# Rescheduling the zeroing of the second accumulator and the item-picking work inside the first graph layer's step loops

A Trainium2 kernel in raw Bass, reviewed for correctness before it was run.

## The reference

~~~python
import numpy as np
import jax
import jax.numpy as jnp
def _softmax(x, axis=-1):
    return jax.nn.softmax(x, axis=axis)
def _gelu(x):
    return jax.nn.gelu(x, approximate=True)
def _silu(x):
    return jax.nn.silu(x)
def _sigmoid(x):
    return jax.nn.sigmoid(x)
def _layernorm(x, axis=-1, eps=1e-05):
    m = jnp.mean(x, axis=axis, keepdims=True)
    v = jnp.var(x, axis=axis, keepdims=True)
    return (x - m) / jnp.sqrt(v + eps)
def _scatter_add(tgt, idx, src, axis=0):
    return tgt.at[idx].add(src)
def _segment_sum(src, seg, n):
    return jax.ops.segment_sum(src, seg, n)
kernel_name = 'mk_rec_standalone_d1_rec_r8_fffba0'
def setup_inputs(seed: int=0):
    np.random.seed(seed)
    _w = jnp.asarray
    def _rec_inputs():
        import jax
        import jax.numpy as jnp
        _rk = jax.random.key(seed)
        r_items = jnp.stack([jax.random.randint(jax.random.fold_in(jax.random.fold_in(_rk, 1), 0), (1024,), 76, 99919, jnp.int32), jax.random.randint(jax.random.fold_in(jax.random.fold_in(_rk, 1), 1), (1024,), 55, 99454, jnp.int32), jax.random.randint(jax.random.fold_in(jax.random.fold_in(_rk, 1), 2), (1024,), 29, 99986, jnp.int32), jax.random.randint(jax.random.fold_in(jax.random.fold_in(_rk, 1), 3), (1024,), 67, 99935, jnp.int32), jax.random.randint(jax.random.fold_in(jax.random.fold_in(_rk, 1), 4), (1024,), 209, 99887, jnp.int32), jax.random.randint(jax.random.fold_in(jax.random.fold_in(_rk, 1), 5), (1024,), 176, 99942, jnp.int32), jax.random.randint(jax.random.fold_in(jax.random.fold_in(_rk, 1), 6), (1024,), 1, 99939, jnp.int32), jax.random.randint(jax.random.fold_in(jax.random.fold_in(_rk, 1), 7), (1024,), 31, 99945, jnp.int32), jax.random.randint(jax.random.fold_in(jax.random.fold_in(_rk, 1), 8), (1024,), 95, 99951, jnp.int32), jax.random.randint(jax.random.fold_in(jax.random.fold_in(_rk, 1), 9), (1024,), 13, 12482, jnp.int32), jax.random.randint(jax.random.fold_in(jax.random.fold_in(_rk, 1), 10), (1024,), 70, 99701, jnp.int32), jax.random.randint(jax.random.fold_in(jax.random.fold_in(_rk, 1), 11), (1024,), 146, 99964, jnp.int32), jax.random.randint(jax.random.fold_in(jax.random.fold_in(_rk, 1), 12), (1024,), 39, 12467, jnp.int32), jax.random.randint(jax.random.fold_in(jax.random.fold_in(_rk, 1), 13), (1024,), 6, 99887, jnp.int32), jax.random.randint(jax.random.fold_in(jax.random.fold_in(_rk, 1), 14), (1024,), 323, 99835, jnp.int32), jax.random.randint(jax.random.fold_in(jax.random.fold_in(_rk, 1), 15), (1024,), 131, 99917, jnp.int32), jax.random.randint(jax.random.fold_in(jax.random.fold_in(_rk, 1), 16), (1024,), 28, 99865, jnp.int32), jax.random.randint(jax.random.fold_in(jax.random.fold_in(_rk, 1), 17), (1024,), 20, 99962, jnp.int32), jax.random.randint(jax.random.fold_in(jax.random.fold_in(_rk, 1), 18), (1024,), 86, 99873, jnp.int32), jax.random.randint(jax.random.fold_in(jax.random.fold_in(_rk, 1), 19), (1024,), 18, 12488, jnp.int32), jax.random.randint(jax.random.fold_in(jax.random.fold_in(_rk, 1), 20), (1024,), 17, 99987, jnp.int32), jax.random.randint(jax.random.fold_in(jax.random.fold_in(_rk, 1), 21), (1024,), 231, 99946, jnp.int32), jax.random.randint(jax.random.fold_in(jax.random.fold_in(_rk, 1), 22), (1024,), 264, 99913, jnp.int32), jax.random.randint(jax.random.fold_in(jax.random.fold_in(_rk, 1), 23), (1024,), 32, 99861, jnp.int32), jax.random.randint(jax.random.fold_in(jax.random.fold_in(_rk, 1), 24), (1024,), 78, 99953, jnp.int32), jax.random.randint(jax.random.fold_in(jax.random.fold_in(_rk, 1), 25), (1024,), 90, 12459, jnp.int32), jax.random.randint(jax.random.fold_in(jax.random.fold_in(_rk, 1), 26), (1024,), 98, 99911, jnp.int32), jax.random.randint(jax.random.fold_in(jax.random.fold_in(_rk, 1), 27), (1024,), 104, 99805, jnp.int32), jax.random.randint(jax.random.fold_in(jax.random.fold_in(_rk, 1), 28), (1024,), 71, 99870, jnp.int32), jax.random.randint(jax.random.fold_in(jax.random.fold_in(_rk, 1), 29), (1024,), 185, 99594, jnp.int32), jax.random.randint(jax.random.fold_in(jax.random.fold_in(_rk, 1), 30), (1024,), 394, 99938, jnp.int32), jax.random.randint(jax.random.fold_in(jax.random.fold_in(_rk, 1), 31), (1024,), 116, 99794, jnp.int32), jax.random.randint(jax.random.fold_in(jax.random.fold_in(_rk, 1), 32), (1024,), 100, 99954, jnp.int32), jax.random.randint(jax.random.fold_in(jax.random.fold_in(_rk, 1), 33), (1024,), 17, 99946, jnp.int32), jax.random.randint(jax.random.fold_in(jax.random.fold_in(_rk, 1), 34), (1024,), 46, 99945, jnp.int32), jax.random.randint(jax.random.fold_in(jax.random.fold_in(_rk, 1), 35), (1024,), 19, 99949, jnp.int32), jax.random.randint(jax.random.fold_in(jax.random.fold_in(_rk, 1), 36), (1024,), 148, 99807, jnp.int32), jax.random.randint(jax.random.fold_in(jax.random.fold_in(_rk, 1), 37), (1024,), 64, 99906, jnp.int32), jax.random.randint(jax.random.fold_in(jax.random.fold_in(_rk, 1), 38), (1024,), 53, 99948, jnp.int32), jax.random.randint(jax.random.fold_in(jax.random.fold_in(_rk, 1), 39), (1024,), 14, 99978, jnp.int32), jax.random.randint(jax.random.fold_in(jax.random.fold_in(_rk, 1), 40), (1024,), 88, 99969, jnp.int32), jax.random.randint(jax.random.fold_in(jax.random.fold_in(_rk, 1), 41), (1024,), 1, 99884, jnp.int32), jax.random.randint(jax.random.fold_in(jax.random.fold_in(_rk, 1), 42), (1024,), 79, 99847, jnp.int32), jax.random.randint(jax.random.fold_in(jax.random.fold_in(_rk, 1), 43), (1024,), 45, 99942, jnp.int32), jax.random.randint(jax.random.fold_in(jax.random.fold_in(_rk, 1), 44), (1024,), 5, 12484, jnp.int32), jax.random.randint(jax.random.fold_in(jax.random.fold_in(_rk, 1), 45), (1024,), 213, 99855, jnp.int32), jax.random.randint(jax.random.fold_in(jax.random.fold_in(_rk, 1), 46), (1024,), 142, 99809, jnp.int32), jax.random.randint(jax.random.fold_in(jax.random.fold_in(_rk, 1), 47), (1024,), 62, 99821, jnp.int32), jax.random.randint(jax.random.fold_in(jax.random.fold_in(_rk, 1), 48), (1024,), 3, 99964, jnp.int32), jax.random.randint(jax.random.fold_in(jax.random.fold_in(_rk, 1), 49), (1024,), 82, 99919, jnp.int32)], axis=1)
        r_inputs = jnp.stack([jax.random.randint(jax.random.fold_in(jax.random.fold_in(_rk, 2), 0), (1024,), 55, 99965, jnp.int32), jax.random.randint(jax.random.fold_in(jax.random.fold_in(_rk, 2), 1), (1024,), 48, 12493, jnp.int32), jax.random.randint(jax.random.fold_in(jax.random.fold_in(_rk, 2), 2), (1024,), 149, 99818, jnp.int32), jax.random.randint(jax.random.fold_in(jax.random.fold_in(_rk, 2), 3), (1024,), 64, 99943, jnp.int32), jax.random.randint(jax.random.fold_in(jax.random.fold_in(_rk, 2), 4), (1024,), 83, 99948, jnp.int32), jax.random.randint(jax.random.fold_in(jax.random.fold_in(_rk, 2), 5), (1024,), 54, 99999, jnp.int32), jax.random.randint(jax.random.fold_in(jax.random.fold_in(_rk, 2), 6), (1024,), 215, 99939, jnp.int32), jax.random.randint(jax.random.fold_in(jax.random.fold_in(_rk, 2), 7), (1024,), 95, 99911, jnp.int32), jax.random.randint(jax.random.fold_in(jax.random.fold_in(_rk, 2), 8), (1024,), 33, 99809, jnp.int32), jax.random.randint(jax.random.fold_in(jax.random.fold_in(_rk, 2), 9), (1024,), 67, 99845, jnp.int32), jax.random.randint(jax.random.fold_in(jax.random.fold_in(_rk, 2), 10), (1024,), 35, 99948, jnp.int32), jax.random.randint(jax.random.fold_in(jax.random.fold_in(_rk, 2), 11), (1024,), 56, 99973, jnp.int32), jax.random.randint(jax.random.fold_in(jax.random.fold_in(_rk, 2), 12), (1024,), 30, 99941, jnp.int32), jax.random.randint(jax.random.fold_in(jax.random.fold_in(_rk, 2), 13), (1024,), 97, 99859, jnp.int32), jax.random.randint(jax.random.fold_in(jax.random.fold_in(_rk, 2), 14), (1024,), 23, 99998, jnp.int32), jax.random.randint(jax.random.fold_in(jax.random.fold_in(_rk, 2), 15), (1024,), 116, 99994, jnp.int32), jax.random.randint(jax.random.fold_in(jax.random.fold_in(_rk, 2), 16), (1024,), 148, 12495, jnp.int32), jax.random.randint(jax.random.fold_in(jax.random.fold_in(_rk, 2), 17), (1024,), 206, 99747, jnp.int32), jax.random.randint(jax.random.fold_in(jax.random.fold_in(_rk, 2), 18), (1024,), 37, 99628, jnp.int32), jax.random.randint(jax.random.fold_in(jax.random.fold_in(_rk, 2), 19), (1024,), 324, 12483, jnp.int32), jax.random.randint(jax.random.fold_in(jax.random.fold_in(_rk, 2), 20), (1024,), 89, 12495, jnp.int32), jax.random.randint(jax.random.fold_in(jax.random.fold_in(_rk, 2), 21), (1024,), 68, 99881, jnp.int32), jax.random.randint(jax.random.fold_in(jax.random.fold_in(_rk, 2), 22), (1024,), 2, 99711, jnp.int32), jax.random.randint(jax.random.fold_in(jax.random.fold_in(_rk, 2), 23), (1024,), 311, 99742, jnp.int32), jax.random.randint(jax.random.fold_in(jax.random.fold_in(_rk, 2), 24), (1024,), 53, 99950, jnp.int32), jax.random.randint(jax.random.fold_in(jax.random.fold_in(_rk, 2), 25), (1024,), 190, 99982, jnp.int32), jax.random.randint(jax.random.fold_in(jax.random.fold_in(_rk, 2), 26), (1024,), 216, 99910, jnp.int32), jax.random.randint(jax.random.fold_in(jax.random.fold_in(_rk, 2), 27), (1024,), 148, 99953, jnp.int32), jax.random.randint(jax.random.fold_in(jax.random.fold_in(_rk, 2), 28), (1024,), 137, 99935, jnp.int32), jax.random.randint(jax.random.fold_in(jax.random.fold_in(_rk, 2), 29), (1024,), 122, 12485, jnp.int32), jax.random.randint(jax.random.fold_in(jax.random.fold_in(_rk, 2), 30), (1024,), 8, 99927, jnp.int32), jax.random.randint(jax.random.fold_in(jax.random.fold_in(_rk, 2), 31), (1024,), 13, 99979, jnp.int32), jax.random.randint(jax.random.fold_in(jax.random.fold_in(_rk, 2), 32), (1024,), 120, 99930, jnp.int32), jax.random.randint(jax.random.fold_in(jax.random.fold_in(_rk, 2), 33), (1024,), 49, 99972, jnp.int32), jax.random.randint(jax.random.fold_in(jax.random.fold_in(_rk, 2), 34), (1024,), 134, 99879, jnp.int32), jax.random.randint(jax.random.fold_in(jax.random.fold_in(_rk, 2), 35), (1024,), 12, 99958, jnp.int32), jax.random.randint(jax.random.fold_in(jax.random.fold_in(_rk, 2), 36), (1024,), 168, 12497, jnp.int32), jax.random.randint(jax.random.fold_in(jax.random.fold_in(_rk, 2), 37), (1024,), 57, 99894, jnp.int32), jax.random.randint(jax.random.fold_in(jax.random.fold_in(_rk, 2), 38), (1024,), 231, 99987, jnp.int32), jax.random.randint(jax.random.fold_in(jax.random.fold_in(_rk, 2), 39), (1024,), 35, 99956, jnp.int32), jax.random.randint(jax.random.fold_in(jax.random.fold_in(_rk, 2), 40), (1024,), 23, 12490, jnp.int32), jax.random.randint(jax.random.fold_in(jax.random.fold_in(_rk, 2), 41), (1024,), 114, 99951, jnp.int32), jax.random.randint(jax.random.fold_in(jax.random.fold_in(_rk, 2), 42), (1024,), 0, 99894, jnp.int32), jax.random.randint(jax.random.fold_in(jax.random.fold_in(_rk, 2), 43), (1024,), 158, 99699, jnp.int32), jax.random.randint(jax.random.fold_in(jax.random.fold_in(_rk, 2), 44), (1024,), 28, 99839, jnp.int32), jax.random.randint(jax.random.fold_in(jax.random.fold_in(_rk, 2), 45), (1024,), 5, 99956, jnp.int32), jax.random.randint(jax.random.fold_in(jax.random.fold_in(_rk, 2), 46), (1024,), 69, 99986, jnp.int32), jax.random.randint(jax.random.fold_in(jax.random.fold_in(_rk, 2), 47), (1024,), 4, 99981, jnp.int32), jax.random.randint(jax.random.fold_in(jax.random.fold_in(_rk, 2), 48), (1024,), 55, 99931, jnp.int32), jax.random.randint(jax.random.fold_in(jax.random.fold_in(_rk, 2), 49), (1024,), 82, 99978, jnp.int32)], axis=1)
        r_alias_inputs = jax.random.randint(jax.random.fold_in(_rk, 3), (1024, 50), 0, 50, jnp.int32)
        return (r_items, r_inputs, r_alias_inputs)
    r_items, r_inputs, r_alias_inputs = _rec_inputs()
    def _L0_rec_setup():
        import jax, jax.numpy as jnp
        import numpy as np
        N = 12500
        D = 128
        B = 1024
        L = 50
        NNZ = 200000
        LAYERS = 2
        W_K = 12.0
        EPS = 1e-12
        def _l2norm(x):
            n = jnp.sqrt(jnp.sum(x * x, axis=-1, keepdims=True))
            return x / jnp.maximum(n, EPS)
        key = jax.random.key(seed)
        ks = jax.random.split(key, 12)
        stdv = 1.0 / np.sqrt(D)
        u = lambda k, shape: jax.random.uniform(k, shape, jnp.float32, -stdv, stdv)
        inp = {'items': jax.random.randint(ks[0], (B, L), 0, N), 'inputs': jax.random.randint(ks[1], (B, L), 0, N), 'alias_inputs': jax.random.randint(ks[2], (B, L), 0, L), 'adj_row': jnp.sort(jax.random.randint(ks[3], (NNZ,), 0, N)), 'adj_col': jax.random.randint(ks[4], (NNZ,), 0, N), 'adj_val': jax.random.uniform(ks[5], (NNZ,), jnp.float32), 'E': u(ks[6], (N, D)), 'pos_emb': u(ks[7], (L, D)), 'w1': u(ks[8], (2 * D, D)), 'w2': u(ks[9], (D, 1)), 'glu1_w': u(ks[10], (D, D)), 'glu1_b': jnp.zeros((D,), jnp.float32), 'glu2_w': u(ks[11], (D, D))}
        return inp
    _L0_rec_all = _L0_rec_setup()
    _L0_rec_in = {k: v for k, v in _L0_rec_all.items() if k in ('adj_row', 'adj_col', 'adj_val', 'E', 'pos_emb', 'w1', 'w2', 'glu1_w', 'glu1_b', 'glu2_w')}
    del _L0_rec_all
    return {'r_items': r_items, 'r_inputs': r_inputs, 'r_alias_inputs': r_alias_inputs, 'L0_rec_adj_row': _L0_rec_in['adj_row'], 'L0_rec_adj_col': _L0_rec_in['adj_col'], 'L0_rec_adj_val': _L0_rec_in['adj_val'], 'L0_rec_E': _L0_rec_in['E'], 'L0_rec_pos_emb': _L0_rec_in['pos_emb'], 'L0_rec_w1': _L0_rec_in['w1'], 'L0_rec_w2': _L0_rec_in['w2'], 'L0_rec_glu1_w': _L0_rec_in['glu1_w'], 'L0_rec_glu1_b': _L0_rec_in['glu1_b'], 'L0_rec_glu2_w': _L0_rec_in['glu2_w']}
def reference(r_items, r_inputs, r_alias_inputs, L0_rec_adj_row, L0_rec_adj_col, L0_rec_adj_val, L0_rec_E, L0_rec_pos_emb, L0_rec_w1, L0_rec_w2, L0_rec_glu1_w, L0_rec_glu1_b, L0_rec_glu2_w):
    import jax
    import jax.numpy as jnp
    def _L0_rec_ref(items, inputs, alias_inputs, adj_row, adj_col, adj_val, E, pos_emb, w1, w2, glu1_w, glu1_b, glu2_w):
        import jax, jax.numpy as jnp
        import numpy as np
        N = 12500
        D = 128
        B = 1024
        L = 50
        NNZ = 200000
        LAYERS = 2
        W_K = 12.0
        EPS = 1e-12
        def _l2norm(x):
            n = jnp.sqrt(jnp.sum(x * x, axis=-1, keepdims=True))
            return x / jnp.maximum(n, EPS)
        def spmm(h):
            return jax.ops.segment_sum(adj_val[:, None] * h[adj_col], adj_row, num_segments=N)
        h = E
        acc = E
        for _ in range(LAYERS):
            h = _l2norm(spmm(h))
            acc = acc + h
        graph_item_embs = acc / (LAYERS + 1)
        hidden = graph_item_embs[items]
        seq_hidden = jnp.take_along_axis(hidden, alias_inputs[..., None], axis=1)
        mask = (inputs != 0).astype(seq_hidden.dtype)[..., None]
        hs = jnp.sum(seq_hidden * mask, axis=1) / jnp.sum(mask, axis=1)
        pos = jnp.flip(pos_emb, axis=0)
        pos_b = jnp.broadcast_to(pos[None], (seq_hidden.shape[0], L, D))
        nh = jnp.tanh(jnp.concatenate([pos_b, seq_hidden], axis=-1) @ w1)
        nh = jax.nn.sigmoid(nh @ glu1_w.T + glu1_b + (hs @ glu2_w.T)[:, None, :])
        beta = nh @ w2 * mask
        sess_emb = jnp.sum(beta * seq_hidden, axis=1)
        select = W_K * _l2norm(sess_emb)
        scores = select @ _l2norm(graph_item_embs).T
        return scores
    y = _L0_rec_ref(r_items, r_inputs, r_alias_inputs, L0_rec_adj_row, L0_rec_adj_col, L0_rec_adj_val, L0_rec_E, L0_rec_pos_emb, L0_rec_w1, L0_rec_w2, L0_rec_glu1_w, L0_rec_glu1_b, L0_rec_glu2_w)
    return y
_drawn_inputs = setup_inputs
def setup_inputs(seed=0):
    import zlib
    import numpy as np
    out = dict(_drawn_inputs(seed))
    spreads = {'L0_rec_glu1_b': (0.0, 0.8)}
    factors = {'L0_rec_pos_emb': 8.0,
     'L0_rec_w1': 8.0,
     'L0_rec_w2': 5.12,
     'L0_rec_glu1_w': 6.648,
     'L0_rec_glu2_w': 27.07}
    for name, (base, spread) in spreads.items():
        noise = np.random.default_rng([zlib.crc32(name.encode()), seed]).standard_normal(out[name].shape)
        drawn = base * np.exp(spread * noise) if base else spread * noise
        out[name] = jnp.asarray(drawn.astype(out[name].dtype))
    for name, factor in factors.items():
        out[name] = (out[name] * factor).astype(out[name].dtype)
    return out
~~~

## The kernel before

This version passed the check below.

Parts that the change does not touch are left out, as marked.

~~~python
from contextlib import ExitStack
import concourse.bass as bass
from concourse import mybir
ALU = mybir.AluOpType
ACT = mybir.ActivationFunctionType
AX_X = mybir.AxisListType.X
F32 = mybir.dt.float32
I32 = mybir.dt.int32
P = 128
LAYERS = 2
BLOCK = 128
TPC = 4
SLOTS = 8
BANKS = 4
UNROLL = 8
NOWHERE = 1 << 20
STAGES = 4
NC = 512
W_K = 12.0
EPS = 1e-12
def rec_kernel(nc, items, inputs, alias, adj_row, adj_col, adj_val, E, pos_emb, w1, w2, glu1_w, glu1_b, glu2_w, out):
    N, D = E.shape
    B, L = items.shape
    NNZ = adj_row.shape[0]
    FULL = NNZ // P
    REST = NNZ - FULL * P
    CHUNKS_E = -(-NNZ // (P * TPC))
    NB = -(-N // BLOCK)
    NP = NB * BLOCK
    STEPS = CHUNKS_E + NB - 1
    TC = -(-NNZ // (P * P))
    SC = -(-STEPS // P)
    LAPS = CHUNKS_E // SLOTS
    KB = B // P
    GS = [4] * (L // 4) + ([L % 4] if L % 4 else [])
    NG = len(GS)
    NCH = -(-N // NC)
    PAIRS = -(-NCH // 2)
    USES = [len(range(i, PAIRS, STAGES)) for i in range(STAGES)]
    C0 = 2
    SHARE = [0] * C0 + [NCH // (NG - C0) + (i < NCH % (NG - C0)) for i in range(NG - C0)]
    CHUNKS = [list(range(sum(SHARE[:g]), sum(SHARE[:g + 1]))) for g in range(NG)]
    LOOPS = STEPS // UNROLL
    FT = FULL % P
    assert 0 < REST < P and LOOPS * UNROLL == STEPS and D == P and TC * P >= CHUNKS_E * TPC
    assert FT and UNROLL % BANKS == 0 and UNROLL % 2 == 0 and NB // 2 <= L <= LOOPS and 2 * (LOOPS - NB // 2) >= 0
    h1_dram = nc.dram_tensor("h1_dram", (NP, D), F32, kind="Internal").ap()
    graph_dram = nc.dram_tensor("graph_dram", (NP, D), F32, kind="Internal").ap()
    with ExitStack() as ctx:
        def sb(name, shape, dt=F32):
            return ctx.enter_context(nc.sbuf_tensor(name, shape, dt))
        def sem(name):
            return ctx.enter_context(nc.semaphore(name))
        def pb(name, shape):
            return ctx.enter_context(nc.psum_tensor(name, shape, F32))
        sumA = sb("sumA", [P, NB, BLOCK])
        sumB = sb("sumB", [P, NB, BLOCK])
        seq = sb("seq", [P, 2, L, D])
        share3 = sb("share3", [P, 5 * SC * P])
        share1 = sb("share1", [P, max(STAGES * 2 * NC, (SLOTS + 2) * TPC * D)])
        ring = share1[:, 0:SLOTS * TPC * D]
        onehot = share1[:, SLOTS * TPC * D:(SLOTS + 2) * TPC * D].rearrange("p (s t f) -> p s t f", s=2, t=TPC)
        stage = share1[:, 0:STAGES * 2 * NC].rearrange("p (s f) -> p s f", s=STAGES)
        share2 = sb("share2", [P, max(3 * TC * P, 8 * NC)])
        rowT = share2[:, 0:TC * P]
        valT = share2[:, TC * P:2 * TC * P]
        colT = share2[:, 2 * TC * P:3 * TC * P].bitcast(I32)
        z = share2[:, 0:2 * NC].rearrange("p (s f) -> p s f", s=2)
        gate = share2[:, 2 * NC:4 * NC].rearrange("p (s f) -> p s f", s=2)
        x_sum = share2[:, 4 * NC:5 * NC]
        sess_sum = share2[:, 5 * NC:6 * NC].rearrange("p (j d) -> p j d", d=D)
        xT = share2[:, 6 * NC:8 * NC].rearrange("p (s f) -> p s f", s=2)
        slot_at = share3[0:1, 1 * SC * P:2 * SC * P].bitcast(I32)
        need_of = share3[0:1, 2 * SC * P:3 * SC * P].bitcast(I32)
        col_at = share3[0:1, 3 * SC * P:4 * SC * P].bitcast(I32)
        sum_at = share3[0:1, 4 * SC * P:5 * SC * P].bitcast(I32)
        free_at = sb("free_at", [1, SLOTS + CHUNKS_E], I32)
        first_row = share3[:, 0:SC * P]
        rel = sb("rel", [P, 2, TPC])
        cur = sb("cur", [P, SLOTS * TPC], I32)
        ident = sb("ident", [P, P])
        scol_i = sb("scol_i", [P, SC], I32)
        scol = sb("scol", [P, SC])
        ccol = sb("ccol", [P, SC])
        bcol = sb("bcol", [P, SC])
        ssq = sb("ssq", [P, NB])
        nrm = sb("nrm", [P, NB])
        inv = sb("inv", [P, NB])
        cur_seq = sb("cur_seq", [P, 2, L], I32)
        rcnt = sb("rcnt", [P, KB])
        w1_sb = sb("w1_sb", [P, 2, D])
        gluT = sb("gluT", [P, 2, D])
        tick = sb("tick", [P, 2])
        w2_row = sb("w2_row", [P, D])
        b1_row = sb("b1_row", [P, D])
# ... lines 96 to 104 left out
        selT = share3[:, 5 * P:6 * P]
        seq_idx = sb("seq_idx", [P, KB * L], I32)
        sq = seq[:, 0, :, :].rearrange("p l d -> p (l d)")
        tiles_sb = seq[:, 1, :, :].rearrange("p l d -> p (l d)").bitcast(I32)[:, 0:TC * 3 * P].rearrange(
            "p (f k e) -> p f k e", k=TC, f=3)
        e_rows = seq[:].rearrange("p a l d -> p (a l d)")[:, 0:NB * D]
        ids_i = seq[:, 1, :, :].rearrange("p l d -> p (l d)").bitcast(I32)[:, 3 * TC * P:3 * TC * P + 3 * KB * L].rearrange(
            "p (f k l) -> p f k l", f=3, k=KB)
        mask = seq[:, 1, 0:4, :].rearrange("p l d -> p (l d)")[:, 0:KB * L]
        items_f = sq[:, 4740:4740 + KB * L].rearrange("p (k l) -> p k l", k=KB)
        alias_f = sq[:, 5140:5140 + KB * L]
        seq_idx_f = sq[:, 5540:5540 + KB * L]
        pick = sq[:, 5940:5940 + L]
        iota50 = sq[:, 6000:6000 + L]
        glu_sb = sq[:, 4096:4096 + 2 * D].rearrange("p (a d) -> p a d", a=2)
        pos_sb = sq[0:L, 4352:4352 + D]
        last_one = sq[:, 4480:4480 + P]
        iota_i = sq[:, 4608:4608 + BLOCK].bitcast(I32)
        key_i = sq[:, 0:CHUNKS_E].bitcast(I32)
        key = sq[:, 512:512 + CHUNKS_E]
# ... lines 125 to 140 left out
        graphT = sumA[:].rearrange("p b f -> p (b f)")
        nh = sumB[:].rearrange("p b f -> p (b f)")[:, 0:L * P]
        iota_ps = ps_iota[:, 0:BLOCK]
        pads_made = sem("pads_made")
        edges_landed = [sem(f"edges_landed{f}") for f in range(3)]
# ... lines 146 to 165 left out
        added = sem("added")
        picked = sem("picked")
        rel_made = sem("rel_made")
        added_e = sem("added_e")
# ... lines 170 to 175 left out
        sumA_zero = sem("sumA_zero")
        zeroed = sem("zeroed")
        h_stored = sem("h_stored")
        g_stored = sem("g_stored")
        seq_idx_ready = sem("seq_idx_ready")
        weights_landed = sem("weights_landed")
        weights_T = sem("weights_T")
        weights_out = sem("weights_out")
        pos_product = sem("pos_product")
        graph_sq = sem("graph_sq")
        graph_ssq = sem("graph_ssq")
        graph_nrm = sem("graph_nrm")
        graph_unit = sem("graph_unit")
        graph_T = sem("graph_T")
        graph_out = [sem("graph_out0"), sem("graph_out1")]
        cur_seq_made = sem("cur_seq_made")
        seq_landed = [[sem(f"seq_landed{p}_{g}") for g in range(-(-L // 4))] for p in range(2)]
        x_ready = sem("x_ready")
        x_copied = sem("x_copied")
        x_added = sem("x_added")
        w_ready = sem("w_ready")
        tanh_done = sem("tanh_done")
        hs_ready = sem("hs_ready")
        hg_ready = sem("hg_ready")
        hg_copied = sem("hg_copied")
        g_ready = sem("g_ready")
        z_made = sem("z_made")
        gate_made = sem("gate_made")
        beta_made = sem("beta_made")
        sess_added = sem("sess_added")
        sess_made = sem("sess_made")
        sess_ssq = sem("sess_ssq")
        sess_nrm = sem("sess_nrm")
        sel_chain = sem("sel_chain")
        sel_ready = sem("sel_ready")
        selT_ready = sem("selT_ready")
        selT_copied = sem("selT_copied")
        e_pad = sem("e_pad")
        scored = sem("scored")
        scores_out = [sem("scores_out0"), sem("scores_out1")]
        stored = [sem(f"stored{i}") for i in range(STAGES)]
        DONE0 = 2
        ADD0 = BANKS
        CH = 14
        CB = NB // CH
        assert CB * CH == NB
        HELPED = [c % 3 == 1 for c in range(CH)]
        def piece(rows, c):
            return rows[:, c * CB:(c + 1) * CB, :]
        def piece_flat(rows, c):
            return piece(rows, c).rearrange("p b f -> p (b f)")
        def nth(c):
            return HELPED[:c].count(HELPED[c])
        def chunks(eng, body):
            with eng.Fori(0, LAPS) as lap:
                for i in range(SLOTS):
                    body(lap * SLOTS + i, lap, i)
            for i in range(CHUNKS_E - LAPS * SLOTS):
                body(LAPS * SLOTS + i, LAPS, i)
        def sessions(body):
            def run(eng):
                body(0, 0, 0)
                body(1, 0, 1)
                with eng.Fori(1, KB // 2) as j:
                    body(j * 2, j, 0)
                    body(j * 2 + 1, j, 1)
            return run
        def laps(body):
            def run(eng):
                body(0, 0, 0, (True, False, False))
                body(1, 0, 1, (True, True, False))
                with eng.Fori(1, KB // 2) as j:
                    body(j * 2, j, 0, (True, True, True))
                    body(j * 2 + 1, j, 1, (True, True, True))
                body(KB, KB // 2, 0, (False, True, True))
                body(KB + 1, KB // 2, 1, (False, False, True))
            return run
        def wait(eng, s, count):
            if not (isinstance(count, int) and count <= 0):
                eng.wait_ge(s, count)
        def width(c):
            return min(NC, N - c * NC)
        def score_slot(kap, par, c):
            return (NCH * par + c) % 2, kap * NCH + (NCH * par + c) // 2
        TABLES, TABLES_F = [], []
        for f, dst in enumerate((colT, rowT, valT)):
            for k in range(0, TC, NC // P):
                TABLES.append((dst, k, min(NC, (TC - k) * P)))
                TABLES_F.append(f)
        assert NCH % 2 == 1 and NG % 2 == 1
        block = ctx.enter_context(nc.Block())
        @block.sync
        def _(sp):
            sp.wait_ge(pads_made, 3)
            for f, arr in enumerate((adj_col, adj_row, adj_val)):
                a = arr if f < 2 else arr.bitcast(I32)
                full = (TC - 1) * P * P
                sp.dma_start(tiles_sb[:, f, 0:TC - 1, :], a[0:full].rearrange("(k p e) -> p k e", p=P, e=P)).then_inc(edges_landed[f], 16)
                sp.dma_start(tiles_sb[0:FT, f, TC - 1, :], a[full:FULL * P].rearrange("(p e) -> p e", e=P)).then_inc(edges_landed[f], 16)
                sp.dma_start(tiles_sb[FT:FT + 1, f, TC - 1, 0:REST], a[FULL * P:NNZ].rearrange("(a e) -> a e", a=1)).then_inc(edges_landed[f], 16)
            for i, arr in enumerate((items, inputs, alias)):
                sp.dma_start(ids_i[:, i, :, :], arr.rearrange("(k p) l -> p k l", p=P)).then_inc(ids_landed, 16)
# ... lines 278 to 283 left out
            def landed(rnd):
                def body(c, lap, slot):
                    sp.wait_ge(gathered[slot], (lap + 1) * (16 * TPC) + rnd * (16 * TPC * (LAPS + (slot < CHUNKS_E % SLOTS))))
                    sp.nop(nofuse=True).then_inc(chunks_landed, 1)
                chunks(sp, body)
            landed(0)
            for c in range(CH):
                sp.wait_ge(rows_ready[HELPED[c]], nth(c) + 1)
                sp.dma_start(h1_dram[c * CB * BLOCK:(c + 1) * CB * BLOCK, :].rearrange("(j p) d -> p j d", p=P),
                             sumA[:, c * CB:(c + 1) * CB, :]).then_inc(h_stored, 16)
            sp.wait_ge(e_pad, 1)
            whole = (NB - 1) * P
            sp.dma_start(e_rows[:, 0:whole].rearrange("p (j d) -> p j d", d=D), E[0:whole, :].rearrange("(j p) d -> p j d", p=P))\
                .then_inc(e_landed, 16)
            sp.dma_start(e_rows[0:N - whole, whole:whole + D], E[whole:N, :]).then_inc(e_landed, 16)
            landed(1)
            for c in range(CH):
                if HELPED[c]:
                    sp.wait_ge(rows_ready[2], nth(c) + 1)
                else:
                    sp.wait_ge(rows_ready[0], HELPED.count(False) + nth(c) + 1)
                sp.dma_start(graph_dram[c * CB * BLOCK:(c + 1) * CB * BLOCK, :].rearrange("(j p) d -> p j d", p=P),
                             sumA[:, c * CB:(c + 1) * CB, :]).then_inc(g_stored, 16)
            def store(k, kap, par):
                for u in range(PAIRS):
# ... lines 309 to 313 left out
                    n0, n1 = cs[0] * NC, min(N, (cs[-1] + 1) * NC)
                    sp.dma_start(out[bass.ds(k * P, P), n0:n1], stage[:, u % STAGES, 0:n1 - n0]).then_inc(stored[u % STAGES], 16)
            for i in range(STAGES):
                sp.nop(nofuse=True).then_inc(stored[i], 16)
            sessions(store)(sp)
            for i in range(STAGES):
                sp.wait_ge(stored[i], 16 * USES[i] * KB + 16)
        @block.gpsimd
        def _(pool):
# ... lines 323 to 335 left out
            pool.iota(scol_i[:], pattern=[[P, SC]], base=0, channel_multiplier=1).then_inc(iotas_made, 1)
            pool.iota(iota_i, pattern=[[1, BLOCK]], base=0, channel_multiplier=0).then_inc(iotas_made, 1)
            pool.memset(sumA[:], 0.0).then_inc(sumA_zero, 1)
            for rnd in range(LAYERS):
                src = E if rnd == 0 else h1_dram
                if rnd == 1:
                    pool.wait_ge(h_stored, 16 * CH)
                def body(c, lap, slot):
                    pool.wait_ge(idx_ready, c + (rnd * CHUNKS_E + 1))
                    pool.nop(nofuse=True)
                    for t in range(TPC):
                        at = slot * TPC + t
                        pool.indirect_dma_start(ring[:, at * D:(at + 1) * D], None, src[:, :],
                                                bass.IndirectOffsetOnAxis(ap=cur[:, at:at + 1], axis=0)).then_inc(gathered[slot], 16)
                chunks(pool, body)
            for c in range(CH):
                if HELPED[c]:
                    pool.wait_ge(scaled, nth(c) + 1)
                    pool.tensor_tensor(piece_flat(sumA, c), piece_flat(sumA, c), piece_flat(sumB, c), ALU.add).then_inc(rows_ready[2], 1)
            pool.wait_ge(g_stored, 16 * CH)
            pool.wait_ge(seq_idx_ready, 1)
            def gather(k, kap, par):
                wait(pool, x_ready, (k - 1) * NG)
                pool.tensor_copy(cur_seq[:, par, :], seq_idx[:, bass.ds(k * L, L)]).then_inc(cur_seq_made, 1)
                pool.wait_ge(cur_seq_made, k + 1)
                pool.nop(nofuse=True)
                for g in range(NG):
# ... lines 363 to 365 left out
                    for l in range(4 * g, 4 * g + GS[g]):
                        pool.indirect_dma_start(seq[:, par, l, :], None, graph_dram[:, :],
                                                bass.IndirectOffsetOnAxis(ap=cur_seq[:, par, l:l + 1], axis=0)).then_inc(seq_landed[par][g], 16)
            sessions(gather)(pool)
        @block.scalar
        def _(act):
# ... lines 372 to 379 left out
            for rnd in range(LAYERS):
                if rnd == 0:
                    for c in range(SLOTS):
                        act.activation(cur[:, c * TPC:(c + 1) * TPC], colT[:, c * TPC:(c + 1) * TPC], ACT.Copy).then_inc(idx_ready, 1)
                    act.wait_ge(stage_tables, 1)
                def body(c, lap, slot):
                    free = act.value_load(free_at[0:1, bass.ds(c, 1)], min_val=0, max_val=STEPS)
                    act.wait_ge(steps_done, free + (rnd * STEPS + DONE0))
                    act.activation(cur[:, slot * TPC:(slot + 1) * TPC], colT[:, bass.ds(c * TPC, TPC)], ACT.Copy).then_inc(idx_ready, 1)
                if rnd == 0:
                    with act.Fori(1, LAPS) as lap:
# ... lines 391 to 405 left out
            for c in range(CH):
                if HELPED[c]:
                    act.wait_ge(rows_ready[2], nth(c) + 1)
                else:
                    act.wait_ge(rows_ready[0], HELPED.count(False) + nth(c) + 1)
                act.activation(piece_flat(sumB, c), piece_flat(sumA, c), ACT.Square).then_inc(graph_sq, 1)
            act.wait_ge(graph_ssq, CH)
            act.activation(nrm[:], ssq[:], ACT.Sqrt).then_inc(graph_nrm, 1)
            for q in range(1, NCH, 2):
# ... lines 415 to 470 left out
        def _(pe):
# ... lines 472 to 481 left out
            for i in range(2):
                pe.wait_ge(tile_out[i], len(TABLES[i::2]))
            pe.matmul(ps_big[:, 0, 0:CHUNKS_E], last_one, rowT[:, TPC - 1:CHUNKS_E * TPC:TPC], start=True, stop=True).then_inc(last_rows, 1)
            for k in range(SC):
                pe.wait_ge(spread_made, k + 1)
# ... lines 487 to 496 left out
            for rnd in range(LAYERS):
                with pe.Fori(0, LOOPS) as r:
                    for i in range(UNROLL):
# ... lines 500 to 508 left out
                        mm.then_inc(steps_done, 1)
            pe.wait_ge(g_stored, 16 * CH)
            for q in range(NCH):
                if q >= 4:
                    pe.wait_ge(graph_out[q % 2], q // 2 - 1)
                for i in range(min(4, NB - 4 * q)):
                    j = 4 * q + i
                    if j % (CB) == 0:
                        pe.wait_ge(graph_unit, j // (CB) + 1)
                    t = pe.transpose(ps_big[:, q % 4, i * P:(i + 1) * P], sumB[:, j, :], ident[:])
                t.then_inc(graph_T, 1)
# ... lines 520 to 578 left out
        def _(dve):
            links = [0]
            def link(ins):
                links[0] += 1
                ins.then_inc(prep, 1)
# ... lines 584 to 593 left out
            dve.wait_ge(last_rows, 1)
            link(dve.tensor_copy(key_i, ps_big[:, 0, 0:CHUNKS_E]))
            link(dve.tensor_scalar(key_i, key_i, BLOCK.bit_length() - 1, None, ALU.arith_shift_right))
            link(dve.memset(key_i[:, CHUNKS_E - 1:CHUNKS_E], NB - 1))
            dve.wait_ge(iotas_made, 4)
            link(dve.tensor_tensor(key, key_i, chunk_no, ALU.add))
            link(dve.memset(free_at[:], 0))
            link(dve.tensor_scalar(free_at[:, SLOTS:], key[0:1, :], 1.0, None, ALU.add))
            link(dve.tensor_copy(scol[:], scol_i[:]))
            for k in range(SC):
                link(dve.tensor_scalar(junk, key, scol[:, k:k + 1], 0.0, ALU.is_lt, ALU.add, accum_out=ccol[:, k:k + 1]))
            link(dve.tensor_tensor(bcol[:], scol[:], ccol[:], ALU.subtract))
            link(dve.memset(spread, 1.0))
            for k in range(SC):
                dve.tensor_scalar(spread[:, k, :], spread[:, k, :], bcol[:, k:k + 1], None, ALU.mult).then_inc(spread_made, 1)
            dve.wait_ge(blocks_ready, 1)
            row = ps_big[0:1, 1, 0:SC * P]
            link(dve.tensor_scalar(first_row, ps_big[:, 1, 0:SC * P], float(BLOCK), None, ALU.mult))
            link(dve.tensor_scalar(sum_at, row, float(BLOCK), None, ALU.mult))
            link(dve.tensor_tensor(chunk_i, stage_no[0:1, :], row, ALU.subtract))
            link(dve.tensor_scalar(need_of, chunk_i, 1.0, None, ALU.add))
            link(dve.tensor_scalar(col_at, chunk_i, float(TPC), None, ALU.mult))
            link(dve.tensor_scalar(chunk_i, chunk_i, SLOTS - 1, None, ALU.bitwise_and))
            link(dve.tensor_scalar(slot_at, chunk_i, float(TPC * D), None, ALU.mult))
            dve.memset(tick[:, 0:1], 0.0).then_inc(stage_tables, 1)
            dve.wait_ge(tile_out[1], len(TABLES[1::2]))
            dve.wait_ge(iota_ready, 1)
            dve.wait_ge(weights_T, 1)
            dve.tensor_copy(posT[:], ps_misc[:, 0:L])
            dve.tensor_copy(gluT[:].rearrange("p a d -> p (a d)"), ps_misc[:, 64:64 + 2 * P]).then_inc(weights_out, 1)
            dve.wait_ge(pos_product, 1)
            dve.tensor_copy(posW[:], ps_misc[:, 0:L])
            dve.wait_ge(sumA_zero, 1)
            dve.memset(tick[:, 0:1], 0.0).then_inc(added, ADD0)
            dve.wait_ge(ids_landed, 48)
            link(dve.tensor_scalar(items_f[:], ids_i[:, 0, :, :], float(N - 1), 0.0, ALU.min, ALU.max))
            link(dve.tensor_scalar(mask, ids_i[:, 1, :, :].rearrange("p k l -> p (k l)"), 0.0, None, ALU.not_equal))
            link(dve.tensor_reduce(rcnt[:], mask.rearrange("p (k l) -> p k l", l=L), AX_X, ALU.add))
            link(dve.reciprocal(rcnt[:], rcnt[:]))
            link(dve.tensor_copy(alias_f[:], ids_i[:, 2, :, :].rearrange("p k l -> p (k l)")))
            dve.tensor_copy(iota50, iota_i[:, 0:L]).then_inc(picked, 1)
            dve.memset(tick[:, 1:2], 0.0).then_inc(squared, 1)
            dve.memset(tick[:, 0:1], 0.0).then_inc(steps_done, DONE0)
            def pick_items(l):
                for k in range(KB):
                    dve.wait_ge(picked, l * KB + k + 1)
                    at = k * L + l
                    dve.scalar_tensor_tensor(out=pick, in0=iota50, scalar=alias_f[:, bass.ds(at, 1)], in1=items_f[:, k, :],
                                             op0=ALU.is_equal, op1=ALU.mult, accum_out=seq_idx_f[:, bass.ds(at, 1)]).then_inc(picked, 1)
            def clear(r):
                two = sumB[:].rearrange("p b f -> p (b f)")[:, bass.ds(r * (2 * BLOCK), 2 * BLOCK)]
                dve.tensor_scalar(two, rowT[:, 0:2 * BLOCK], 0.0, None, ALU.mult).then_inc(zeroed, 1)
            for rnd in range(LAYERS):
                acc = (sumA, sumB)[rnd]
                accf = acc[:].rearrange("p b f -> p (b f)")
                def square(s, b):
                    dve.wait_ge(added, s + (rnd * STEPS + ADD0 + 1))
                    dve.wait_ge(squared, s + (rnd * STEPS + 1))
                    rows = accf[:, bass.ds(b, BLOCK)]
                    dve.scalar_tensor_tensor(out=sq_junk, in0=rows, scalar=1.0, in1=rows, op0=ALU.mult, op1=ALU.mult,
                                             accum_out=ssq[:, bass.ds(b >> (BLOCK.bit_length() - 1), 1)]).then_inc(squared, 1)
                def make_onehot(s, i, between=None):
                    col = dve.value_load(col_at[0:1, bass.ds(s, 1)], min_val=0, max_val=CHUNKS_E * TPC)
                    dve.wait_ge(steps_done, s + (rnd * STEPS + 1 + DONE0 - 2))
                    dve.tensor_scalar(rel[:, i % 2, :], rowT[:, bass.ds(col, TPC)], first_row[:, bass.ds(s, 1)], None,
                                      ALU.subtract).then_inc(rel_made, 1)
                    if between:
                        between()
                    dve.wait_ge(rel_made, s + (rnd * (STEPS + 1) + 1))
                    for t in range(TPC):
                        ins = dve.tensor_scalar(onehot[:, i % 2, t, :], iota_ps, rel[:, i % 2, t:t + 1], valT[:, bass.ds(col + t, 1)],
                                                ALU.is_equal, ALU.mult)
                    ins.then_inc(onehot_made, 1)
                def body(r, extra):
                    b = None
                    for i in range(UNROLL):
                        s = r * UNROLL + i
                        before = (lambda s=s - 1, b=b: square(s, b)) if i else None
                        make_onehot(s + 1, i + 1, before)
                        b = dve.value_load(sum_at[0:1, bass.ds(s, 1)], min_val=0, max_val=(NB - 1) * BLOCK)
                        dve.wait_ge(steps_done, s + (rnd * STEPS + 1 + DONE0))
                        dve.wait_ge(added, s + (rnd * STEPS + ADD0))
                        dve.wait_ge(squared, s + (rnd * STEPS + 1))
                        dst = accf[:, bass.ds(b, BLOCK)]
                        dve.tensor_tensor(dst, dst, ps_big[:, i % BANKS, 0:D], ALU.add).then_inc(added, 1)
                    extra(r)
                    square(s, b)
                def nothing(r):
                    pass
                def add_e(r):
                    dve.wait_ge(e_landed, 32)
                    at = (r - (LOOPS - NB // 2)) * (2 * D)
                    dst = sumA[:].rearrange("p b f -> p (b f)")[:, bass.ds(at, 2 * D)]
                    dve.tensor_tensor(dst, dst, e_rows[:, bass.ds(at, 2 * D)], ALU.add).then_inc(added_e, 1)
                    dve.wait_ge(added_e, (r - (LOOPS - NB // 2)) * 2 + 1)
                    dve.tensor_scalar(dst, dst, 1.0 / (LAYERS + 1), None, ALU.mult).then_inc(added_e, 1)
                make_onehot(0, 0)
                if rnd == 0:
                    def pick_and_clear(r):
                        pick_items(r)
                        clear(r)
                    with dve.Fori(0, NB // 2) as r:
                        body(r, pick_and_clear)
                    with dve.Fori(NB // 2, L) as r:
                        body(r, pick_items)
                    with dve.Fori(L, LOOPS) as r:
                        body(r, nothing)
                    dve.wait_ge(zeroed, NB // 2)
                    dve.wait_ge(picked, KB * L + 1)
                    link(dve.tensor_scalar(seq_idx_f, seq_idx_f, float(1 - NP), None, ALU.add))
                    link(dve.tensor_tensor(seq_idx_f, seq_idx_f, mask, ALU.mult))
                    link(dve.tensor_scalar(seq_idx[:], seq_idx_f, float(NP - 1), None, ALU.add))
                    dve.memset(tick[:, 0:1], 0.0).then_inc(seq_idx_ready, 1)
                else:
                    with dve.Fori(0, LOOPS - NB // 2) as r:
                        body(r, nothing)
                    with dve.Fori(LOOPS - NB // 2, LOOPS) as r:
                        body(r, add_e)
                    dve.wait_ge(added_e, NB // 2 * 2)
                if rnd == 0:
                    dve.memset(e_rows[:, (NB - 1) * D:NB * D], 0.0).then_inc(e_pad, 1)
                dve.wait_ge(nrm_made, rnd + 1)
                dve.tensor_scalar(nrm[:], nrm[:], EPS, (1.0, LAYERS + 1.0)[rnd], ALU.max, ALU.mult).then_inc(tail_v, 1)
                dve.wait_ge(tail_v, rnd + 1)
                dve.reciprocal(inv[:], nrm[:]).then_inc(inv_made, 1)
                dve.wait_ge(inv_made, rnd + 1)
                for c in range(CH):
                    if HELPED[c]:
                        continue
                    if rnd == 0:
                        ins = dve.tensor_tensor(piece(acc, c), piece(acc, c),
                                                inv[:, c * CB:(c + 1) * CB].unsqueeze(2).to_broadcast([P, CB, BLOCK]), ALU.mult)
                    else:
                        for j in range(c * CB, (c + 1) * CB):
                            dst = sumA[:, j, :]
                            ins = dve.scalar_tensor_tensor(out=dst, in0=acc[:, j, :], scalar=inv[:, j:j + 1], in1=dst,
                                                           op0=ALU.mult, op1=ALU.add)
                    ins.then_inc(rows_ready[0], 1)
            for c in range(CH):
                w = CB * BLOCK
                dve.wait_ge(graph_sq, c + 1)
                dve.tensor_reduce(ssq[:, c * CB:(c + 1) * CB],
                                  sumB[:, c * CB:(c + 1) * CB, :], AX_X, ALU.add).then_inc(graph_ssq, 1)
            dve.wait_ge(graph_nrm, 1)
            dve.tensor_scalar(nrm[:], nrm[:], EPS, None, ALU.max).then_inc(tail_v, 1)
            dve.wait_ge(tail_v, LAYERS + 1)
            dve.reciprocal(inv[:], nrm[:]).then_inc(tail_v, 1)
            dve.wait_ge(tail_v, LAYERS + 2)
            for j in range(NB):
                ins = dve.tensor_scalar(sumB[:, j, :], sumA[:, j, :], inv[:, j:j + 1], None, ALU.mult)
                if (j + 1) % (CB) == 0:
                    ins.then_inc(graph_unit, 1)
            for q in range(0, NCH, 2):
                dve.wait_ge(graph_T, q + 1)
                w = min(4, NB - 4 * q) * P
                dve.tensor_copy(graphT[:, q * NC:q * NC + w], ps_big[:, q % 4, 0:w]).then_inc(graph_out[0], 1)
            def add_x(k, par, g):
# ... lines 751 to 757 left out
                else:
                    dve.wait_ge(x_added, n)
                    dve.tensor_tensor(x_sum[:, 0:w], x_sum[:, 0:w], x, ALU.add).then_inc(x_added, 1)
            def mean(k):
                dve.wait_ge(x_added, (k + 1) * NG)
                dve.tensor_reduce(hsT, x_sum.rearrange("p (j b) -> p b j", b=P), AX_X, ALU.add).then_inc(hs_ready, 1)
            def share(k):
                dve.wait_ge(hg_ready, k + 1)
                wait(dve, z_made, k * NG)
                dve.scalar_tensor_tensor(out=hg, in0=hg_ps, scalar=rcnt[:, bass.ds(k, 1)], in1=b1_row[:],
                                         op0=ALU.mult, op1=ALU.add).then_inc(hg_copied, 1)
                dve.wait_ge(hg_copied, k + 1)
            def add_z(k, par, g):
# ... lines 771 to 774 left out
                dve.tensor_tensor(z[:, (par + g) % 2, 0:w].rearrange("p (j b) -> p j b", b=P),
                                  ps_g[:, (par + g) % 2, 0:w].rearrange("p (j b) -> p j b", b=P),
                                  hg.unsqueeze(1).to_broadcast([P, GS[g], P]), ALU.add).then_inc(z_made, 1)
            def weigh(k, par, g):
                n = k * NG + g
                dve.wait_ge(gate_made, n + 1)
                for j in range(GS[g]):
                    l = 4 * g + j
                    v = gate[:, (par + g) % 2, j * P:(j + 1) * P]
                    t = dve.scalar_tensor_tensor(out=v, in0=v, scalar=1.0, in1=w2_row[:], op0=ALU.mult, op1=ALU.mult,
                                                 accum_out=beta[:, l:l + 1])
                t.then_inc(beta_made, 1)
# ... lines 787 to 791 left out
                for j in range(GS[g]):
                    l = 4 * g + j
                    x = seq[:, par, l, :]
                    if g == 0:
                        t = dve.tensor_scalar(sess_sum[:, j, :], x, beta[:, l:l + 1], None, ALU.mult)
                    else:
                        t = dve.scalar_tensor_tensor(out=sess_sum[:, j, :], in0=x, scalar=beta[:, l:l + 1], in1=sess_sum[:, j, :],
                                                     op0=ALU.mult, op1=ALU.add)
                t.then_inc(sess_added, 1)
            def session(k):
                dve.wait_ge(sess_added, (k + 1) * NG)
                wait(dve, sel_ready, k)
                dve.tensor_reduce(sess, sess_sum.rearrange("p j d -> p d j"), AX_X, ALU.add).then_inc(sess_made, 1)
                dve.wait_ge(sess_made, k + 1)
                dve.scalar_tensor_tensor(out=sess_sq, in0=sess, scalar=1.0, in1=sess, op0=ALU.mult, op1=ALU.mult,
                                         accum_out=sess_n[:, 0:1]).then_inc(sess_ssq, 1)
            def select(k):
                dve.wait_ge(sess_nrm, k + 1)
                dve.tensor_scalar(sess_n[:, 2:3], sess_n[:, 1:2], EPS, None, ALU.max).then_inc(sel_chain, 1)
                dve.wait_ge(sel_chain, k * 2 + 1)
                dve.reciprocal(sess_n[:, 3:4], sess_n[:, 2:3]).then_inc(sel_chain, 1)
                dve.wait_ge(sel_chain, k * 2 + 2)
                dve.tensor_scalar(sel, sess, sess_n[:, 3:4], W_K, ALU.mult, ALU.mult).then_inc(sel_ready, 1)
            def selected(k):
                dve.wait_ge(selT_ready, k + 1)
# ... lines 817 to 825 left out
            def lap(k, kap, par, has):
                takes, weighs, scores = has
                for g in range(NG):
                    if takes:
                        add_x(k, par, g)
                    if scores and g == 0:
                        select(k - 2)
                    if weighs:
# ... lines 834 to 848 left out
            dve.wait_ge(graph_out[1], NCH // 2)
            dve.memset(tick[:, 0:1], 0.0).then_inc(scores_out[0], 1)
            nc.disable_value_cache = True
            laps(lap)(dve)
_INS = ['r_items', 'r_inputs', 'r_alias_inputs', 'L0_rec_adj_row', 'L0_rec_adj_col', 'L0_rec_adj_val', 'L0_rec_E',
        'L0_rec_pos_emb', 'L0_rec_w1', 'L0_rec_w2', 'L0_rec_glu1_w', 'L0_rec_glu1_b', 'L0_rec_glu2_w']
_OUTS = [((1024, 12500), 'float32')]
def kernel(**inputs):
# ... lines 857 to 862 left out
    for name in _INS:
        a = _np.ascontiguousarray(inputs[name])
        arrays[f"in_{name}_dram"] = a
        args.append(nc.dram_tensor(f"in_{name}_dram", a.shape, _mybir.dt.from_np(a.dtype), kind="ExternalInput").ap())
    for i, (shape, dtype) in enumerate(_OUTS):
        dt = _mybir.dt.from_np(_np.dtype(dtype))
        args.append(nc.dram_tensor(f"out_{i}_dram", shape, dt, kind="ExternalOutput").ap())
# ... lines 870 to 873 left out
~~~

## The change

The second accumulator `sumB` has to be zero before layer 1, and the clearing shared its loop trips with the per-position item picking. The new version gives the first `L` trips to `pick_items` alone and puts the clearing in the trips after them. It clears one whole piece of `CB` blocks per trip, with a short unrolled tail for the pieces left over. This removes one of the three loops, evens out the extra Vector work per trip and cuts the number of clearing instructions from 49 to 14.

~~~diff
--- before.py
+++ after.py
@@ -42,9 +42,9 @@
     CHUNKS = [list(range(sum(SHARE[:g]), sum(SHARE[:g + 1]))) for g in range(NG)]
     LOOPS = STEPS // UNROLL
     FT = FULL % P
     assert 0 < REST < P and LOOPS * UNROLL == STEPS and D == P and TC * P >= CHUNKS_E * TPC
-    assert FT and UNROLL % BANKS == 0 and UNROLL % 2 == 0 and NB // 2 <= L <= LOOPS and 2 * (LOOPS - NB // 2) >= 0
+    assert FT and UNROLL % BANKS == 0 and UNROLL % 2 == 0 and L <= LOOPS and 2 * (LOOPS - NB // 2) >= 0
     h1_dram = nc.dram_tensor("h1_dram", (NP, D), F32, kind="Internal").ap()
     graph_dram = nc.dram_tensor("graph_dram", (NP, D), F32, kind="Internal").ap()
     with ExitStack() as ctx:
         def sb(name, shape, dt=F32):
@@ -217,9 +217,9 @@
         DONE0 = 2
         ADD0 = BANKS
         CH = 14
         CB = NB // CH
-        assert CB * CH == NB
+        assert CB * CH == NB and LOOPS <= L + CH
         HELPED = [c % 3 == 1 for c in range(CH)]
         def piece(rows, c):
             return rows[:, c * CB:(c + 1) * CB, :]
         def piece_flat(rows, c):
@@ -640,10 +640,10 @@
                     at = k * L + l
                     dve.scalar_tensor_tensor(out=pick, in0=iota50, scalar=alias_f[:, bass.ds(at, 1)], in1=items_f[:, k, :],
                                              op0=ALU.is_equal, op1=ALU.mult, accum_out=seq_idx_f[:, bass.ds(at, 1)]).then_inc(picked, 1)
             def clear(r):
-                two = sumB[:].rearrange("p b f -> p (b f)")[:, bass.ds(r * (2 * BLOCK), 2 * BLOCK)]
-                dve.tensor_scalar(two, rowT[:, 0:2 * BLOCK], 0.0, None, ALU.mult).then_inc(zeroed, 1)
+                rows = sumB[:].rearrange("p b f -> p (b f)")[:, bass.ds((r - L) * (CB * BLOCK), CB * BLOCK)]
+                dve.tensor_scalar(rows, rowT[:, 0:CB * BLOCK], 0.0, None, ALU.mult).then_inc(zeroed, 1)
             for rnd in range(LAYERS):
                 acc = (sumA, sumB)[rnd]
                 accf = acc[:].rearrange("p b f -> p (b f)")
                 def square(s, b):
@@ -688,23 +688,15 @@
                     dve.wait_ge(added_e, (r - (LOOPS - NB // 2)) * 2 + 1)
                     dve.tensor_scalar(dst, dst, 1.0 / (LAYERS + 1), None, ALU.mult).then_inc(added_e, 1)
                 make_onehot(0, 0)
                 if rnd == 0:
-                    def pick_and_clear(r):
-                        pick_items(r)
-                        clear(r)
-                    with dve.Fori(0, NB // 2) as r:
-                        body(r, pick_and_clear)
-                    with dve.Fori(NB // 2, L) as r:
+                    with dve.Fori(0, L) as r:
                         body(r, pick_items)
                     with dve.Fori(L, LOOPS) as r:
-                        body(r, nothing)
-                    dve.wait_ge(zeroed, NB // 2)
-                    dve.wait_ge(picked, KB * L + 1)
-                    link(dve.tensor_scalar(seq_idx_f, seq_idx_f, float(1 - NP), None, ALU.add))
-                    link(dve.tensor_tensor(seq_idx_f, seq_idx_f, mask, ALU.mult))
-                    link(dve.tensor_scalar(seq_idx[:], seq_idx_f, float(NP - 1), None, ALU.add))
-                    dve.memset(tick[:, 0:1], 0.0).then_inc(seq_idx_ready, 1)
+                        body(r, clear)
+                    for c in range(LOOPS - L, CH):
+                        clear(L + c)
+                    dve.wait_ge(zeroed, CH)
                 else:
                     with dve.Fori(0, LOOPS - NB // 2) as r:
                         body(r, nothing)
                     with dve.Fori(LOOPS - NB // 2, LOOPS) as r:
~~~

## The check

The check is the build for the chip, then a run in the instruction-level simulator with its race detector on. The run must end, and the outputs must be finite and agree with the reference within bounds. The ways it can end:

A. it passes
B. a data race: two accesses to the same memory (SBUF, PSUM or DRAM) that nothing orders, a PSUM bank conflict among them
C. a semaphore race: a wait that different increments can meet, or an increment or clear that is not ordered with a wait and can change what the wait sees
D. deadlock or hang: instructions wait on each other for ever, whether the build finds the cycle, the simulator stops, or the run times out
E. NaN or inf turns up in an output or on the way
F. wrong values: finite, but they differ from the reference by more than the check allows
G. a read of memory that was never written or still holds another tile's data, or an access out of bounds
H. the build refuses the kernel: no space, an operand or instruction that the hardware rules do not allow, or a check of the builder such as low-precision accumulation
I. the chip stops the program with an error

## The review, before the run

Sizes: `NB` = 98, `CHUNKS_E` = 391, `STEPS` = 488, `LOOPS` = 61, `L` = 50, `KB` = 8, `CH` = 14, `CB` = 7.

**Loop cover.** `Fori(0, L)` and `Fori(L, LOOPS)` cover trips 0..49 and 50..60, so every step still runs once. `make_onehot`, `square` and the add are unchanged. `steps_done`, `added` and `squared` count as before.

**Clearing.** `clear(r)` writes piece `r - L`. The loop clears pieces 0..10. The tail `for c in range(LOOPS - L, CH)` clears 11, 12 and 13. Fourteen pieces of 896 columns make 12544 = `NB * BLOCK`, the whole of `sumB`. The source `rowT[:, 0:CB * BLOCK]` is 896 of 1664 columns and holds finite row numbers, so the product with 0.0 is zero. There are 14 increments of `zeroed` against `dve.wait_ge(zeroed, CH)`. The new assert holds, 61 <= 64. The wait precedes layer 1's first use of `sumB`. In the code shown, layer 0 accumulates into `sumA`, and nothing else touches `sumB` then.

**Picking.** `pick_items(l)` runs for l = 0..49, with `picked` going from 1 to 401. Each pick waits for the one before it. Nothing now waits for the last one at 401. The later load of E over `items_f`, `alias_f` and `seq_idx_f` waits for `e_pad`, which a later instruction of the same in-order Vector queue raises. That ordering looks sound.

**What consumed the picks.** This place deserves the least trust. The old branch ended with three linked operations that turned `seq_idx_f` and `mask` into `seq_idx`. Then came `dve.memset(tick[:, 0:1], 0.0).then_inc(seq_idx_ready, 1)`. The change deletes all four, together with `dve.wait_ge(picked, KB * L + 1)`, and no hunk puts them back. The omitted lines are unchanged, so they cannot hold a moved copy.

GpSimd still runs `pool.wait_ge(seq_idx_ready, 1)` after `pool.wait_ge(g_stored, 16 * CH)`. The semaphore had a single visible producer, which supplied exactly the one increment needed. It now stays at 0 and the wait cannot be met.

Both graph layers can finish: the `indirect_dma_start` gathers into `ring`, the helped additions and the stores to `graph_dram` all come before that wait. GpSimd then stops before `sessions(gather)(pool)`. It never raises `cur_seq_made` and never issues a gather for `seq_landed`. Without session rows, `x_ready` does not advance, so the Vector laps stop. The score stores on SP never reach their final `stored` counts. The run cannot end.

**Could something else fail first?**
- The never-written `seq_idx` is read only by `pool.tensor_copy(cur_seq[:, par, :], seq_idx[...])`, which is behind the blocked wait. No uninitialised read or bad gather index is reached.
- The `e_pad` memset covers flat columns 12416..12543. These overlap the alias part of `ids_i`, whose copy to `alias_f` was linked long before.
- The moved clears use the same Vector instruction form as before, only wider, and the offsets stay in range. The build has nothing new to refuse.
- PSUM use, one-hot buffers and ring slots are untouched.
- Restoring only the increment would not be enough. The three index operations must also run before `e_pad`, because the E load overwrites their inputs.

Chances: A 2%, B 3%, C 1%, D 90%, E 1%, F 1%, G 1%, H 1%, I 0%.

Forecast: D

## The result

The version deadlocked.

~~~text
DeadlockException: Deadlock detected!
simulate(): machine quiescent with 34 timeline(s) still parked — deadlock:
  core 0 I-1150: parked on SemWait { wait: SyncWait { sync_type: semaphore, id: 148, ant_name: Some("seq_idx_ready"), wait_mode: sem_ge_imm, wait_value: Some(1), wait_reg: None }, receive_overhead_ns: 35 }
  core 0 I-1152: parked on DeviceAcquire { device: Engine { engine: Pool, component: WAIT_STAGE }, role: OTHER, parts: DeviceParts { mask: 65535, mode: 0 } }
  core 0 I-13466: parked on DeviceAcquire { device: Engine { engine: Activation, component: WAIT_STAGE }, role: OTHER, parts: DeviceParts { mask: 65535, mode: 0 } }
  core 0 I-221: parked on SemWait { wait: SyncWait { sync_type: semaphore, id: 209, ant_name: Some("scores_out0"), wait_mode: sem_ge_imm, wait_value: Some(2), wait_reg: None }, receive_overhead_ns: 0 }
  core 0 I-2685: parked on SemWait { wait: SyncWait { sync_type: semaphore, id: 187, ant_name: Some("x_ready"), wait_mode: sem_ge_imm, wait_value: Some(1), wait_reg: None }, receive_overhead_ns: 8 }
  core 0 I-2687: parked on DeviceAcquire { device: Engine { engine: Activation, component: WAIT_STAGE }, role: OTHER, parts: DeviceParts { mask: 65535, mode: 0 } }
  core 0 I-2689: parked on DeviceAcquire { device: Engine { engine: Activation, component: WAIT_STAGE }, role: OTHER, parts: DeviceParts { mask: 65535, mode: 0 } }
  core 0 I-2690: parked on DeviceAcquire { device: Engine { engine: Activation, component: WAIT_STAGE }, role: OTHER, parts: DeviceParts { mask: 65535, mode: 0 } }
  core 0 I-2691: parked on DeviceAcquire { device: Engine { engine: Activation, component: WAIT_STAGE }, role: OTHER, parts: DeviceParts { mask: 65535, mode: 0 } }
  core 0 I-2692: parked on DeviceAcquire { device: Engine { engine: Activation, component: WAIT_STAGE }, role: OTHER, parts: DeviceParts { mask: 65535, mode: 0 } }
  core 0 I-2695: parked on DeviceAcquire { device: Engine { engine: Activation, component: WAIT_STAGE }, role: OTHER, parts: DeviceParts { mask: 65535, mode: 0 } }
  core 0 I-5004: parked on DeviceAcquire { device: Engine { engine: PE, component: WAIT_STAGE }, role: OTHER, parts: DeviceParts { mask: 65535, mode: 0 } }
  core 0 I-5004: parked on SemWait { wait: SyncWait { sync_type: semaphore, id: 161, ant_name: Some("seq_landed0_0"), wait_mode: sem_ge_imm, wait_value: Some(64), wait_reg: None }, receive_overhead_ns: 29 }
  core 0 I-5005: parked on DeviceAcquire { device: Engine { engine: PE, component: WAIT_STAGE }, role: OTHER, parts: DeviceParts { mask: 65535, mode: 0 } }
[cut]
~~~

## The repair

A later version passed the same check. Against the failing version:

~~~diff
--- before.py
+++ after.py
@@ -690,18 +690,23 @@
                 make_onehot(0, 0)
                 if rnd == 0:
                     with dve.Fori(0, L) as r:
                         body(r, pick_items)
                     with dve.Fori(L, LOOPS) as r:
                         body(r, clear)
                     for c in range(LOOPS - L, CH):
                         clear(L + c)
                     dve.wait_ge(zeroed, CH)
+                    dve.wait_ge(picked, KB * L + 1)
+                    link(dve.tensor_scalar(seq_idx_f, seq_idx_f, float(1 - NP), None, ALU.add))
+                    link(dve.tensor_tensor(seq_idx_f, seq_idx_f, mask, ALU.mult))
+                    link(dve.tensor_scalar(seq_idx[:], seq_idx_f, float(NP - 1), None, ALU.add))
+                    dve.memset(tick[:, 0:1], 0.0).then_inc(seq_idx_ready, 1)
                 else:
                     with dve.Fori(0, LOOPS - NB // 2) as r:
                         body(r, nothing)
                     with dve.Fori(LOOPS - NB // 2, LOOPS) as r:
                         body(r, add_e)
                     dve.wait_ge(added_e, NB // 2 * 2)
                 if rnd == 0:
                     dve.memset(e_rows[:, (NB - 1) * D:NB * D], 0.0).then_inc(e_pad, 1)
                 dve.wait_ge(nrm_made, rnd + 1)
~~~

## Why

**The fault.** The fault is a set of deleted lines. In layer 0's branch the old Vector program ended with `dve.wait_ge(picked, KB * L + 1)`, three linked operations that built `seq_idx`, and `dve.memset(tick[:, 0:1], 0.0).then_inc(seq_idx_ready, 1)`. The change rewrote that branch around `clear` and dropped all five. The branch now ends with `dve.wait_ge(zeroed, CH)`.

**Code order.** In GpSimd's program the waiter comes after both layers' gathers and helped additions. It is `pool.wait_ge(seq_idx_ready, 1)`, directly after `pool.wait_ge(g_stored, 16 * CH)` and before `sessions(gather)(pool)`. In the old Vector program the increment stood after layer 0's step loops, ahead of the `e_pad` memset and all of layer 1. In the failing version no visible line increments `seq_idx_ready`, so there is no cycle: the wait has no producer.

**How the message arises.** I-1150 is parked on `seq_idx_ready` with `wait_value: Some(1)`. I-1152 is queued for the Pool wait stage. GpSimd's `g_stored` wait stands just before, so it was met and the graph rows were stored. No session gather was issued after that.

The other parked waits follow:
- `seq_landed0_0` waits for 64, which is the four gathers of group 0 at 16 each.
- `x_ready` waits for its first increment.
- `scores_out0` waits for 2. Vector's memset before the laps gives it one, and anything beyond presumably comes from score work that needs the sessions; those lines are left out.

With nothing left to move, the simulator reported the machine quiescent with 34 timelines parked.

**The repair.** It puts the five lines back after `dve.wait_ge(zeroed, CH)`. The memset with `.then_inc(seq_idx_ready, 1)` supplies the increment that the parked wait lacked. The three index operations give the gathers their contents: `seq_idx` is written nowhere else in the visible code. With only the increment restored, GpSimd's copy into `cur_seq` would read a never-written `seq_idx` (not run).

The `picked` wait makes the index arithmetic follow the last pick. The count fits: one increment for the `iota50` copy plus 8 × 50 picks is 401, which is `KB * L + 1`.

The place matters too. `seq_idx_f` and `mask` lie inside the range `e_rows` covers, and SP loads E there after `e_pad`. The restored lines stand before `e_pad`, as they did in the passing version. The repair is therefore a cure and does not merely silence the check.

**Unrelated lines.** The two-loop split, the per-piece `clear`, the tail over pieces 11 to 13, the `zeroed` count of 14 and both assert edits all stay in the version that passed. They had no part in the failure.

**Not settled.** The tool text is cut, and it does not name the engine of every parked instruction. Because the failing run never reached the session phase, it says nothing about what other errors the unwritten `seq_idx` would have produced. Some lines that use these semaphores are left out, but none of them raised `seq_idx_ready`, as the parked wait shows.

## On a chip

A chip would most likely hang too, since GpSimd would wait on a semaphore that nothing raises and the execute would end in a timeout. This rests on the code and on the Trainium skill's "Debugging Trainium Hangs" page, which lists unsatisfiable semaphore waits among the usual causes of kernel hangs. It was not run on a chip.

## The review in hindsight

The forecast was right, and for the right reason. The deciding step was to read the removed side of the diff for its effects: "The change deletes all four, together with `dve.wait_ge(picked, KB * L + 1)`, and no hunk puts them back." It then looked for the consumer, found `pool.wait_ge(seq_idx_ready, 1)` in GpSimd's program, and noted that the left-out lines could not hold a moved copy because they are unchanged.

The predicted spread also matched the dump. `x_ready` is parked at its first count, and a wait on `seq_landed0_0` is parked at 64.

The remark that the index operations must run before `e_pad` agrees with where the repair puts them.

One step rested on queue order. The review called the missing `picked` wait sound because a later instruction of "the same in-order Vector queue" raises `e_pad`. Nothing in the run speaks against it: layer 1 needs the load of E before the `g_stored` wait that was met, and the printed text, which is cut, reports no race. In the repaired version the explicit wait for 401 stands between the last pick and the index arithmetic that reads `seq_idx_f`, so queue order is not relied on there.

## What to carry to other kernels

When a change restructures loops, list every wait, every semaphore increment and every buffer write on the removed lines, and find each one again on the added lines. Then search the other engines' programs for waits on those semaphores: a wait for more than the semaphore's present count, whose only producer was deleted, never ends, however sound the new loops are. When restoring such a block, restore the data it produced and the waits it relied on along with the signal, and check that any load that reuses its input buffers waits, through a semaphore, until the block has finished.
